# A change to a kernel

A Trainium2 kernel in raw Bass. Each change is traced through the code before it is run; then its result is given, and at the end why.

## The inputs

From the reference program:

~~~python
kernel_name = 'mk_flamingo_gated_d2_seqx_r8_fbb3c4'
~~~

The reference program's inputs, by name, type and shape:

~~~text
x: float32 [16, 128, 256]
ctx_2048: float32 [16, 128, 256]
g_xattn: float32 [2]
g_ffn: float32 [2]
L0_ffn_W_syn: float32 [1024, 256]
L0_ffn_b_syn: float32 [1024]
L0_ffn_W_out: float32 [256, 1024]
L0_ffn_b_out: float32 [256]
L0_ffn_gamma: float32 [256]
L0_ffn_beta: float32 [256]
L1_xattn_ssm_kernel: float32 [16, 256]
L1_xattn_D: float32 [16]
L1_ffn_gate_w: float32 [64, 256]
L1_ffn_w_gate_up: float32 [64, 352, 256]
L1_ffn_w_down: float32 [64, 256, 176]
L1_ffn_ws_gate_up: float32 [704, 256]
L1_ffn_ws_down: float32 [256, 352]
~~~

## The kernel

This version passes the check below. Parts that the changes do not touch are left out, as marked.

~~~python
import concourse.bass as bass
from concourse import mybir
from contextlib import ExitStack
def build(nc, x, ctxn, ctxT, ctxH, toep, gates_in, wsynT, woutT, bsyn, bout, gamma, beta, ssm_D,
          gateT, wexp, wd1, wsgu, wsd, out):
    f32, bf16, i32, u32 = mybir.dt.float32, mybir.dt.bfloat16, mybir.dt.int32, mybir.dt.uint32
    ALU = mybir.AluOpType
    ACT = mybir.ActivationFunctionType
    AX = mybir.AxisListType
    P = 128
    NT = 16
    D = 256
# ... lines 13 to 24 left out
    T = NT * P
    E = 64
    K = 6
    F = 176
    F1 = F - P
    GU = 368
    CAP = 256
    ROW = 272
    CT, CE, CW = D, D + 1, D + 1 + K
    FS = [(0, P), (P, P), (2 * P, 96)]
    FSH = 352
    MAXB = 96
    NPAIR = NT // 2
    xs_rows = nc.dram_tensor("xs_rows", (E * T + P, ROW), f32, kind="Internal").ap()
    rows_v = xs_rows[0:E * T, :].rearrange("(e c) d -> e c d", c=T)
    acc = [nc.dram_tensor(f"acc{i}", (T + 2 * P, D), f32, kind="Internal").ap() for i in range(2)]
    with ExitStack() as ctx:
        def sb(name, shape, dt=f32):
            return ctx.enter_context(nc.sbuf_tensor(name, shape, dt))
        def sem(name):
            return ctx.enter_context(nc.semaphore(name))
        X = sb("X", [P, NT, D])
        Z = sb("Z", [P, NT * N])
# ... lines 48 to 51 left out
        H2 = sb("H2", [P, NT, D])
# ... lines 53 to 62 left out
        ctx_s = sb("ctx_s", [P, 2, D])
# ... lines 64 to 67 left out
        hs = sb("hs", [P, 2, D])
        hTs = sb("hTs", [P, 2, 2, P])
        bsyn_b = sb("bsyn_b", [P, N])
        bout_b = sb("bout_b", [P, D])
        gam_b = sb("gam_b", [P, D])
        bet_b = sb("bet_b", [P, D])
        D_b = sb("D_b", [P, NH])
        ident = sb("ident", [P, P])
# ... lines 76 to 99 left out
        up = sb("up", [P, NT], u32); dn = sb("dn", [P, NT], u32)
# ... lines 101 to 106 left out
        bad_i = sb("bad_i", [P, 1], i32)
        H = Z[:, 0:NT * ROW].rearrange("p (t d) -> p t d", t=NT)
        back = [b.rearrange("p (t d) -> p t d", t=NT) for b in (qT[:, :, :, :].rearrange("p l b i -> p (l b i)"), Z[:, 0:NT * D])]
# ... lines 110 to 112 left out
        sil0 = H2f[:, 3072:3584].rearrange("p (a t) -> p a t", a=2)
        sil1 = H2f[0:F1, 3584:4096].rearrange("p (a t) -> p a t", a=2)
        qTf = qT[:, :, :, :].rearrange("p l b i -> p (l b i)")
        hid0 = qTf[:, 0:512].rearrange("p (a t) -> p a t", a=2)
        hid1 = qTf[:, 512:1024].rearrange("p (a t) -> p a t", a=2)
        xs_sb = Z[:, 8448:8448 + 8 * ROW].rearrange("p (a b d) -> p a b d", a=4, b=2)
        w_sb = Z[:, 10624:10624 + 4 * (2 * GU + D)].rearrange("p (a f) -> p a f", a=4)
        xT = qTf[:, 2176:2176 + 1024].rearrange("p (a k t) -> p a k t", a=2, k=2)
        wtf = wt[:, :, :].rearrange("p a n -> p (a n)")
        wsgu_sb = wtf[:, 0:2 * 2 * FSH].rearrange("p (k f) -> p k f", k=2)
        wgu_sb = w_sb[:, :, 0:2 * GU].rearrange("p a (k f) -> p a k f", k=2)
        wd0_sb = w_sb[:, :, 2 * GU:2 * GU + D]
        wd1_sb = wtf[:, 1408:1408 + 4 * D].rearrange("p (a d) -> p a d", a=4)
        hidf = hidden[:, :, :].rearrange("p a n -> p (a n)")
        oh = hidf[:, 0:4 * K * E].rearrange("p (a q k e) -> p a q k e", a=2, q=2, k=K)
        hidTf = hidT[:, :, :].rearrange("p a n -> p (a n)")
        prod = hidTf[:, 0:2 * K * E].rearrange("p (q k e) -> p q k e", q=2, k=K)
        y_sb = hidTf.rearrange("p (a b d) -> p a b d", a=4, b=2)
        hst = hidTf[:, 1024:1024 + 4 * D].rearrange("p (a q d) -> p a q d", a=2, q=2)
        fill = sb("fill", [P, 2, ROW])
        wsd_sb = sb("wsd_sb", [P, 3, D])
# ... lines 134 to 148 left out
        e6 = sb("e6", [P, 2, 2, K])
# ... lines 150 to 154 left out
        slotf = sb("slotf", [P, 2, K])
        slot = sb("slot", [P, NT, K], i32)
        wsel = sb("wsel", [P, 4, 2, K])
        wtok = sb("wtok", [P, 8, 2])
        toki = sb("toki", [P, 8, 2], i32)
        cnt_f = sb("cnt_f", [E, P])
        nb_i = sb("nb_i", [E, P], i32)
        nb_j = sb("nb_j", [E, P], i32)
        nb_b = sb("nb_b", [E, P], bf16)
        ov_s = sb("ov_s", [P, 12])
        ov_w = sb("ov_w", [P, 3, E])
        ov_c = sb("ov_c", [P, 2, E])
        bvals = sb("bvals", [P, 3, P])
        rows_f = sb("rows_f", [P, 3, P])
        gidx = sb("gidx", [P, P], i32)
        gvalid = sb("gvalid", [P, P])
# ... lines 171 to 177 stand in the diff
        pT, pA, pC, pY = banks[0:2], banks[2:4], banks[4:6], banks[6:8]
        r_turn, r_log = banks[0], [banks[1], banks[7]]
        s_up, s_y = banks[2:5], banks[5:7]
        junk = qT[:, :, :, :].rearrange("p l b i -> p (l b i)").bitcast(bf16).rearrange("p (t n) -> p t n", n=N)
        ajunk = hh[:, :, :].rearrange("p a n -> p (a n)").bitcast(bf16).rearrange("p (t n) -> p t n", n=N)
        x_in = [sem(f"x_in{c}") for c in range(4)]
        small_in = sem("small_in")
        wraw_in = sem("wraw_in")
        consts = sem("consts")
        w_ready = sem("w_ready")
        wabs_ready = sem("wabs_ready")
# ... lines 189 to 262 left out
        guA_done = sem("guA_done")
        guC_done = sem("guC_done")
        silA_done = sem("silA_done")
        silC_done = sem("silC_done")
        y_done = sem("y_done")
        y_ready = sem("y_ready")
        tok_ready = sem("tok_ready")
        nb_ready = sem("nb_ready")
        ov_done = sem("ov_done")
        bval_ready = sem("bval_ready")
        brow_done = sem("brow_done")
# ... lines 274 to 283 stand in the diff
        o_silu = sem("o_silu")
        o_hid = sem("o_hid")
        o_y = sem("o_y")
        o_yr = sem("o_yr")
# ... lines 288 to 294 stand in the diff
        xs_in = [sem(f"xs_in{s}") for s in range(4)]
        ctx_in = [sem("ctx_in0"), sem("ctx_in1")]
        head_in = [sem("head_in0"), sem("head_in1")]
        tick = {n: sem("tick_" + n) for n in ("pool", "dve", "sp", "pe", "act")}
        def alone(eng, name):
            eng.sem_inc(tick[name], 1)
        def there(t):
            return type(t) is not int or 0 <= t < NT
        def later(t):
            return type(t) is not int or t >= 2
        EARLY, LATE = 6, NT - 2
# ... lines 306 to 317 left out
        def _(sp):
# ... lines 319 to 331 left out
            with sp.Fori(1, NT // 2) as i:
                for par in range(2):
# ... lines 334 to 336 left out
                    alone(sp, "sp")
# ... lines 338 to 343 left out
            with sp.Fori(1, NH // 2) as i:
                for par in range(2):
# ... lines 346 to 348 left out
                    alone(sp, "sp")
# ... lines 350 to 355 left out
            def load_weights(e, s, done):
                sp.dma_start(w_sb[:, s, :], wexp[e]).then_inc(done, 16)
                sp.dma_start(wd1_sb[0:F1, s, :], wd1[e]).then_inc(done, 16)
            def load_rows(e, s):
                sp.dma_start(xs_sb[:, s].rearrange("p b d -> p (b d)"),
                             rows_v[e, 0:CAP, :].rearrange("(p b) d -> p (b d)", b=2)).then_inc(xs_in[s], 16)
            sp.wait_ge(o3_ready, 2 * NH)
            sp.wait_ge(wd1_zero, 1)
            for s in range(4):
                load_weights(s, s, w_in[s])
            sp.wait_ge(scattered, 16 * NT * K)
            for s in range(4):
                load_rows(s, s)
            with sp.Fori(1, E // 4) as i:
                for s in range(4):
                    e = 4 * i + s
                    sp.wait_ge(tok_ready, e - 3)
                    sp.wait_ge(y_done, e - 3)
# ... lines 374 to 392 stand in the diff
                             acc[0][c * 4 * P:(c + 1) * 4 * P, :].rearrange("(t p) d -> p t d", p=P)).then_inc(back_in[c], 16)
            for c in range(4):
                if c < 3:
                    sp.wait_ge(sum_done, c + 1)
                else:
                    sp.wait_ge(sum3_step, 2)
                sp.dma_start(out[4 * c:4 * c + 4].rearrange("t p d -> p t d"), X[:, 4 * c:4 * c + 4, :]).then_inc(out_done, 16)
            sp.wait_ge(out_done, 64)
        @block.gpsimd
        def _(pool):
            pool.memset(ident[:, :], 0.0)
# ... lines 404 to 408 left out
            pool.affine_select(out=ident[:, :], in_=ident[:, :], compare_op=ALU.not_equal, fill=1.0,
# ... lines 410 to 419 left out
            pool.memset(fill[:, :, :], 0.0).then_inc(p_step, 1)
            pool.wait_ge(p_step, 2)
            pool.affine_select(out=tri[:, :], in_=tri[:, :], compare_op=ALU.is_gt, fill=0.0,
                               base=0, pattern=[[1, P]], channel_multiplier=-1)
            pool.affine_select(out=trii[:, :], in_=trii[:, :], compare_op=ALU.is_ge, fill=0.0,
                               base=0, pattern=[[1, E]], channel_multiplier=-1)
            for t_, base, pat, cm in ((iota_e, 0, [[1, E]], 0), (iota_row, 0, [[T, E]], 0), (pid, 0, [[0, 1]], 1),
                                      (dump, E * T, [[0, 1]], 1)):
                pool.iota(t_[:, :], pattern=pat, base=base, channel_multiplier=cm, allow_small_or_imprecise_dtypes=True)
            pow_input(0)
            def pow_tile(t, ready, done):
                pool.wait_ge(ready, t + 1)
                alone(pool, "pool")
                pool.tensor_tensor(rstd[:, bass.ds(t, 1)], mv[:, t, 1:2], neghalf[:, 0:1], ALU.pow).then_inc(done, 1)
# ... lines 434 to 443 left out
            for a_ in acc:
                for c in range(T // P // 8):
                    pool.dma_start(a_[8 * c * P:8 * (c + 1) * P, :].rearrange("(p r) d -> p r d", r=8),
                                   fill[:, 0:1, 0:D].to_broadcast([P, 8, D])).then_inc(zeroed, 16)
                pool.dma_start(a_[T:T + 2 * P, :].rearrange("(p r) d -> p r d", r=2),
                               fill[:, 0:1, 0:D].to_broadcast([P, 2, D])).then_inc(zeroed, 16)
            pool.wait_ge(zeroed, 16 * 6)
            pool.iota(fill[:, :, CT:CT + 1], pattern=[[P, 2], [0, 1]], base=T, channel_multiplier=1,
                      allow_small_or_imprecise_dtypes=True).then_inc(c_done, 1)
            pool.wait_ge(c_done, 1)
            with pool.Fori(0, E) as i:
                pool.dma_start(rows_v[i, 0:CAP, :].rearrange("(p b) d -> p (b d)", b=2),
                               fill[:, :, :].rearrange("p b d -> p (b d)")).then_inc(filled, 16)
# ... lines 457 to 479 left out
            pool.memset(wd1_sb[:, :, :], 0.0).then_inc(wd1_zero, 1)
            pool.iota(H[:, :, CT:CT + 1], pattern=[[P, NT], [0, 1]], base=0, channel_multiplier=1, allow_small_or_imprecise_dtypes=True)
            pool.memset(H[:, :, CW + K:ROW], 0.0).then_inc(c_done, 1)
            pool.wait_ge(prod_done, NH)
            pool.memset(hid1[:, :, :], 0.0).then_inc(hid1_zero, 1)
# ... lines 485 to 487 left out
            pool.wait_ge(filled, 16 * E)
            for i in range(NPAIR // 2):
                for par in range(2):
                    u = 2 * i + par
                    pool.wait_ge(slots_ready, u + 1)
                    for q in range(2):
                        for k in range(K):
                            pool.indirect_dma_start(
                                out=xs_rows[:, :],
                                out_offset=bass.IndirectOffsetOnAxis(ap=slot[:, 2 * u + q, k:k + 1], axis=0),
# ... lines 498 to 509 stand in the diff
                alone(pool, "pool")
                if not (first and g < 2):
                    pool.wait_ge(added[s % 2], 32 * turn)
                    alone(pool, "pool")
                for j in range(2):
                    pool.indirect_dma_start(
                        out=acc[s % 2][:, :], out_offset=bass.IndirectOffsetOnAxis(ap=toki[:, g, j:j + 1], axis=0),
                        in_=y_sb[:, s, j, :], in_offset=None, compute_op=ALU.add).then_inc(added[s % 2], 16)
            for g in range(8):
                add_rows(0, g, True)
# ... lines 520 to 540 stand in the diff
            pool.tensor_tensor(X[:, 12:16, :], X[:, 12:16, :], back[0][:, 12:16, :], ALU.add).then_inc(sum3_step, 1)
        @block.tensor
        def _(pe):
            pe.wait_ge(consts, 1)
            def scores(b, par):
                pe.wait_ge(ctx_in[par], 16 * (b - par) + 32)
                pe.wait_ge(qn_ready, b + 1)
                if later(b):
                    pe.wait_ge(attn_ready, b - 1)
                for e in range(2):
                    m = pe.matmul(psum[:, par, e * D:(e + 1) * D], ctx_s[:, par, e * P:(e + 1) * P], qn[:, par, :],
                                  start=True, stop=True)
                m.then_inc(sc_done, 1)
            def mix(b, par):
# ... lines 555 to 558 left out
                for e in range(2):
                    m = pe.matmul(psum[:, 2, 0:D], vTs[:, par, e, :], attn[:, par, e, :], start=(e == 0), stop=(e == 1))
                m.then_inc(pv_done, 1)
            def turn(b, par):
# ... lines 563 to 565 left out
                for k in range(2):
                    m = pe.transpose(psum[:, 3, k * P:(k + 1) * P], hs[:, par, k * P:(k + 1) * P], ident[:, :])
# ... lines 568 to 594 left out
            def turn_hidden(b, par):
# ... lines 596 to 598 left out
                for c in range(8):
                    m = pe.transpose(psum[:, 2 + 2 * par + c // 4, (c % 4) * P:(c % 4 + 1) * P],
                                     hidden[:, par, c * P:(c + 1) * P], ident[:, :])
                m.then_inc(hidT_full, 1)
            def project(b, par):
# ... lines 604 to 606 left out
                for c in range(8):
                    m = pe.matmul(psum[:, par, 0:D], hidT[:, par, c * P:(c + 1) * P], wout[:, c, :], start=(c == 0), stop=(c == 7))
                m.then_inc(o_done, 1)
            def turn_q(b, par):
# ... lines 611 to 613 left out
                for k in range(2):
                    m = pe.transpose(psum[:, 6 + par, k * P:(k + 1) * P], hs[:, par, k * P:(k + 1) * P], ident[:, :])
# ... lines 616 to 637 left out
            def sum_queries(h, par):
                pe.wait_ge(halves_ready, h + 1)
                for l in range(2):
                    for s in range(HD // 2):
                        m = pe.matmul(psum[:, 4 * par + l, OS:OS + P], ident[:, :],
# ... lines 643 to 655 left out
            for b in range(NT):
                if b >= 4:
                    pe.wait_ge(x3_done, b - 3)
                for l in range(2):
                    m = pe.transpose(psum[:, b % 4, l * P:(l + 1) * P], OT[:, l, b, :], ident[:, :])
# ... lines 661 to 669 left out
            def logits(u, par):
                pe.wait_ge(h_ready, u + 1)
                for q in range(2):
                    for k in range(2):
                        m = pe.transpose(r_turn[:, k * CAP + q * P:k * CAP + (q + 1) * P],
                                         hst[:, par, q, k * P:(k + 1) * P], ident[:, :])
                m.then_inc(rT_full, 1)
                pe.wait_ge(rT_ready, u + 1)
                for q in range(2):
                    for k in range(2):
                        m = pe.matmul(r_log[par][:, E * q:E * q + E], xT[:, par, k, q * P:(q + 1) * P],
                                      gate_sb[:, k, :], start=(k == 0), stop=(k == 1))
                m.then_inc(logits_done, 1)
            def rank_and_share(u, par):
# ... lines 684 to 686 left out
                for c, (f0, fw) in enumerate(FS):
                    for g in range(2):
                        for k in range(2):
                            m = pe.matmul(s_up[c][0:fw, g * CAP:(g + 1) * CAP],
                                          wsgu_sb[:, k, g * FSH + f0:g * FSH + f0 + fw],
                                          xT[:, par, k, :], start=(k == 0), stop=(k == 1))
                    m.then_inc(sgu_done, 1)
                pe.wait_ge(shid_ready, 3 * u + 3)
                for j in range(2):
                    for c, (f0, fw) in enumerate(FS):
                        m = pe.matmul(s_y[par][:, j * D:(j + 1) * D], shid[0:fw, par, c, j * P:(j + 1) * P],
# ... lines 698 to 709 left out
            pe.matmul(pT[0][0:E, 0:P], macc[:, 0, :], ones[:, :], start=True, stop=True)
            pe.matmul(pT[0][:, P:P + E], ones[:, :], macc[:, 0, :], start=True, stop=True).then_inc(load_done, 1)
            pe.wait_ge(nb_ready, 1)
            pe.matmul(pT[1][:, 0:E], nb_b[:, :], trii[:, :], start=True, stop=True)
            pe.matmul(pT[1][:, E:2 * E], nb_b[:, :], tri[0:E, 0:E], start=True, stop=True).then_inc(ov_done, 1)
            pe.wait_ge(bval_ready, 1)
            for v in range(3):
                m = pe.matmul(pY[0][:, v * P:(v + 1) * P], bvals[:, v, :], ident[:, :], start=True, stop=True)
            m.then_inc(brow_done, 1)
            pe.wait_ge(ov_ready, 1)
            def transposes(i, s, first):
# ... lines 721 to 724 left out
                for j in range(2):
                    for k in range(2):
                        m = pe.transpose(pT[par][:, k * CAP + j * P:k * CAP + (j + 1) * P],
                                         xs_sb[:, s, j, k * P:(k + 1) * P], ident[:, :])
                m.then_inc(xT_full, 1)
            def up(i, s, first):
# ... lines 731 to 735 left out
                for g in range(2):
                    for k in range(2):
                        m = pe.matmul(pA[par][:, g * CAP:(g + 1) * CAP], wgu_sb[:, s, k, g * P:(g + 1) * P],
                                      xT[:, par, k, :], start=(k == 0), stop=(k == 1))
                m.then_inc(guA_done, 1)
                for k in range(2):
                    m = pe.matmul(pC[par][0:GU - 2 * P, 0:CAP], wgu_sb[:, s, k, 2 * P:GU],
                                  xT[:, par, k, :], start=(k == 0), stop=(k == 1))
                m.then_inc(guC_done, 1)
            def down(i, s):
                e, par = 4 * i + s, s % 2
                pe.wait_ge(xhid_ready, e + 1)
                for j in range(2):
                    pe.matmul(pY[par][:, j * D:(j + 1) * D], hid0[:, par, j * P:(j + 1) * P],
                              wd0_sb[:, s, :], start=True, stop=False)
                    m = pe.matmul(pY[par][:, j * D:(j + 1) * D], hid1[:, par, j * P:(j + 1) * P],
                                  wd1_sb[:, s, :], start=False, stop=True)
                m.then_inc(y_done, 1)
# ... lines 754 to 758 left out
            transposes(0, 2, False)
            up(0, 1, True)
            down(0, 0)
            transposes(0, 3, False)
            up(0, 2, False)
            down(0, 1)
            with pe.Fori(1, E // 4) as i:
                for s in range(4):
                    transposes(i, s, False)
                    up(i - (s == 0), (s - 1) % 4, False)
                    down(i - (s < 2), (s - 2) % 4)
# ... lines 770 to 794 stand in the diff
                                (bet_b, beta, D), (D_b, ssm_D, NH)):
                act.dma_start(dst[:, :], bc(src, n)).then_inc(small_in, 16)
            act.wait_ge(small_in, 96)
            act.activation(tg[:, :], gates[:, :], ACT.Tanh).then_inc(tg_ready, 1)
            def soft(b, par):
                act.wait_ge(smax_ready, b + 1)
                if later(b):
                    act.wait_ge(pv_done, b - 1)
                for e in range(2):
                    m = act.activation(attn[:, par, e, :], psum[:, par, e * D:(e + 1) * D], ACT.Exp,
                                       bias=nsmax[:, par, e:e + 1], scale=1.0 / 16, accum_out=asum[:, par, e:e + 1])
                m.then_inc(attn_ready, 1)
            def evac_h(b, par):
# ... lines 808 to 810 left out
                act.activation(hTs[:, par], psum[:, 3, 0:D].rearrange("p (k c) -> p k c", k=2), ACT.Copy).then_inc(hT_ready, 1)
# ... lines 812 to 818 left out
            for r in range(ROUNDS):
                act.wait_ge(thr_ready, r + 1)
                with act.Fori(NTD, NT) as t:
                    m = act.activation(ajunk[:, t - NTD, :], z[:, t, :], ACT.Sign, bias=nthr[:, bass.ds(t, 1)],
                                       accum_out=cnt[:, bass.ds(t, 1)])
# ... lines 824 to 826 left out
            for half in range(2):
                with act.Fori(NTD, NT) as t:
                    if half == 0:
                        m = act.activation(junk[:, t - NTD, :], z[:, t, :], ACT.Relu, bias=hib[:, bass.ds(t, 1)], scale=-BIG)
                    else:
                        m = act.activation(junk[:, t - NTD, :], junk[:, t - NTD, :], ACT.Sign, accum_out=below[:, bass.ds(t, 1)])
# ... lines 833 to 835 left out
            def evac_hidden(b, par):
# ... lines 837 to 839 left out
                act.activation(hidT[:, par, :].rearrange("p (a n) -> p a n", a=2), psum[:, 2 + 2 * par:4 + 2 * par, :],
                               ACT.Copy).then_inc(hidT_ready, 1)
            def evac_q(b, par):
                act.wait_ge(qT_full, b + 1)
                act.activation(qT[:, :, b, :], psum[:, 6 + par, 0:D].rearrange("p (k c) -> p k c", k=2), ACT.Copy).then_inc(qT_ready, 1)
# ... lines 845 to 850 left out
            def keep_sums(h, par):
                for l in range(2):
                    act.wait_ge(osum_done, 2 * h + l + 1)
                    act.activation(OT[:, l, :, bass.ds(h * HD, HD)],
                                       psum[:, 4 * par + l, OS:OS + P].rearrange("p (b j) -> p b j", j=HD), ACT.Copy).then_inc(o3_ready, 1)
# ... lines 856 to 858 left out
            def evac_x(u, par):
                act.wait_ge(rT_full, u + 1)
                act.activation(xT[:, par], r_turn[:, :].rearrange("p (k c) -> p k c", k=2), ACT.Copy).then_inc(rT_ready, 1)
            def exponents(u, par):
                act.wait_ge(negmax_ready, u + 1)
                for q in range(2):
                    act.activation(e64[:, par, q], lg[:, par, q], ACT.Exp, bias=negmax[:, par, q:q + 1],
                                   accum_out=sum64[:, par, q:q + 1])
                    m = act.activation(e6[:, par, q], top8[:, par, q, 0:K], ACT.Exp, bias=negmax[:, par, q:q + 1])
                m.then_inc(exp_done, 1)
            def shared_silu(u, par):
                for c, (f0, fw) in enumerate(FS):
                    act.wait_ge(sgu_done, 3 * u + c + 1)
                    act.activation(ssil[0:fw, par, c], s_up[c][0:fw, 0:CAP], ACT.Silu).then_inc(ssilu_done, 1)
# ... lines 873 to 883 left out
            def evac(e, par, first):
# ... lines 885 to 887 left out
                act.activation(xT[:, par], pT[par][:, :].rearrange("p (k c) -> p k c", k=2), ACT.Copy).then_inc(xT_ready, 1)
            def silu(e, par, first):
# ... lines 890 to 892 left out
                act.activation(sil0[:, par], pA[par][:, 0:CAP], ACT.Silu).then_inc(silA_done, 1)
                act.wait_ge(guC_done, e + 1)
                act.activation(sil1[:, par], pC[par][0:F1, 0:CAP], ACT.Silu).then_inc(silC_done, 1)
            evac(0, 0, True)
            evac(1, 1, True)
            silu(0, 0, True)
            evac(2, 0, False)
            silu(1, 1, True)
            evac(3, 1, False)
            silu(2, 0, False)
            with act.Fori(1, E // 2 - 1) as i:
                evac(2 * i + 2, 0, False)
                silu(2 * i + 1, 1, False)
                evac(2 * i + 3, 1, False)
# ... lines 907 to 919 stand in the diff
            def link(ins):
                v["k"] += 1
                ins.then_inc(v_step, 1)
                dve.wait_ge(v_step, v["at"] + v["k"])
            def tiles(lo_, hi_, per, body):
                start = v["at"] + v["k"]
                with dve.Fori(lo_, hi_) as i:
                    v["at"], v["k"] = start + (i - lo_) * per, 0
                    body(i)
                    assert v["k"] == per, (v["k"], per)
# ... lines 930 to 935 left out
            def moments(src, t, signal):
                alone(dve, "dve")
                link(dve.bn_stats(stats[:, 0, :], src))
                alone(dve, "dve")
                link(dve.bn_aggr(mvt[:, 0, :], stats[:, 0, :]))
                dve.tensor_tensor(mv[:, t, :], mvt[:, 0, :], eps2[:, :], ALU.add).then_inc(signal, 1)
            def input_moments(c):
                dve.wait_ge(x_in[c], 16)
                alone(dve, "dve")
                run(4 * c, 4 * c + 4, lambda t: dve.bn_stats(stats[:, t, :], X[:, t, :]))
                alone(dve, "dve")
# ... lines 947 to 957 left out
            def weight_scales():
# ... lines 959 to 962 left out
                link(dve.tensor_scalar(wsc[:, :], psum[:, 7, 0:2], 1.0 / (D * N), None, ALU.mult))
# ... lines 964 to 971 left out
            def query(b, par):
# ... lines 973 to 976 left out
                dve.tensor_scalar(qn[:, par, :], X[:, b, :], mv[:, b, 0:1], rstd[:, bass.ds(b, 1)], ALU.subtract, ALU.mult).then_inc(qn_ready, 1)
# ... lines 978 to 988 left out
            def add1(b, par):
                dve.wait_ge(pv_done, b + 1)
                m = dve.scalar_tensor_tensor(X[:, b, :], psum[:, 2, 0:D], tg[:, 0:1], X[:, b, :], ALU.mult, ALU.add)
# ... lines 992 to 994 left out
            def norm_h(b, par):
# ... lines 996 to 999 left out
                dve.tensor_scalar(hs[:, par, :], X[:, b, :], mv[:, b, 0:1], rstd[:, bass.ds(b, 1)], ALU.subtract, ALU.mult).then_inc(hs_ready, 1)
# ... lines 1001 to 1040 left out
            def count(t, at):
                return dve.tensor_scalar(junk[:, t, :], z[:, t, :], at[:, bass.ds(t, 1)], 0.0, ALU.is_ge, ALU.add,
                                         accum_out=cnt[:, bass.ds(t, 1)])
# ... lines 1044 to 1084 left out
            for t in range(NT):
# ... lines 1086 to 1088 left out
                alone(dve, "dve")
# ... lines 1090 to 1099 left out
            link(dve.tensor_tensor(m9s[:, :, :], iota9[:, None, :].to_broadcast([P, NT, 9]), t1[:, :, None].to_broadcast([P, NT, 9]), ALU.is_equal))
# ... lines 1101 to 1104 left out
            n_bad = dve.value_load(bad_i[0:1, 0:1], min_val=0, max_val=P)
            with dve.If(n_bad > 0):
                with dve.Fori(0, NT) as t:
# ... lines 1108 to 1111 left out
                    for q in range((TOPK - 1) // 8):
                        alone(dve, "dve")
# ... lines 1114 to 1116 left out
                        alone(dve, "dve")
# ... lines 1118 to 1120 left out
                    alone(dve, "dve")
# ... lines 1122 to 1124 left out
                    dve.tensor_copy(thr[:, bass.ds(t, 1)], m8[:, 0, (TOPK - 1) % 8:(TOPK - 1) % 8 + 1]).then_inc(p_step, 1)
# ... lines 1126 to 1129 left out
            def make_hidden(b, par):
                if later(b):
                    dve.wait_ge(hidT_full, b - 1)
                dve.scalar_tensor_tensor(hidden[:, par, :], z[:, b, :], thr[:, bass.ds(b, 1)], z[:, b, :], ALU.is_ge, ALU.mult).then_inc(hid_ready, 1)
            def residual(b, par):
                dve.wait_ge(o_done, b + 1)
                dve.wait_ge(h2b_done, b + 1)
                link(dve.scalar_tensor_tensor(H2[:, b, :], psum[:, par, 0:D], wsc[:, 1:2], H2[:, b, :], ALU.mult, ALU.add))
                moments(H2[:, b, :], b, var3_ready)
            def add2(b):
                dve.wait_ge(rstd3_ready, b + 1)
                link(dve.scalar_tensor_tensor(H2[:, b, :], H2[:, b, :], mv[:, b, 0:1], gam_b[:, :], ALU.subtract, ALU.mult))
                link(dve.scalar_tensor_tensor(X[:, b, :], H2[:, b, :], rstd[:, bass.ds(b, 1)], X[:, b, :], ALU.mult, ALU.add))
                moments(X[:, b, :], b, var4_ready)
            def query3(b, par):
# ... lines 1145 to 1147 left out
                dve.tensor_scalar(hs[:, par, :], X[:, b, :], mv[:, b, 0:1], rstd[:, bass.ds(b, 1)], ALU.subtract, ALU.mult).then_inc(qs_ready, 1)
# ... lines 1149 to 1158 left out
            def diag(h, par, i, first):
# ... lines 1160 to 1162 left out
                dve.scalar_tensor_tensor(tdiag[:, par, :], ident[:, :], D_b[:, bass.ds(h, 1)], toep_s[:, par, 0, :], ALU.mult, ALU.add).then_inc(tdiag_ready, 1)
            def times_q(h, par):
# ... lines 1165 to 1168 left out
                for d in range(HD):
                    n = HD - d
                    y = Y[:, :, :, at:at + n]
                    q0 = qT[:, :, :, bass.ds(h * HD, n)].rearrange("p l (g b) i -> p (l g) b i", g=2)
                    m = dve.tensor_tensor(R[:, :, :, d:HD, d], y, q0, ALU.mult)
                    if d:
                        q1 = qT[:, :, :, bass.ds(h * HD + d, n)].rearrange("p l (g b) i -> p (l g) b i", g=2)
# ... lines 1176 to 1191 left out
            def x3_stats(b):
                dve.wait_ge(x3_done, b + 1)
                alone(dve, "dve")
                dve.bn_stats(stats[:, b, :], X[:, b, :]).then_inc(stats_done, 1)
            def x3_moments(g):
                dve.wait_ge(stats_done, 4 * g + 4)
                alone(dve, "dve")
# ... lines 1199 to 1203 left out
            for b in range(NT):
                dve.wait_ge(o3T_done, b + 1)
                dve.scalar_tensor_tensor(X[:, b, :], psum[:, b % 4, 0:D], tg[:, 2:3], X[:, b, :], ALU.mult, ALU.add).then_inc(x3_done, 1)
# ... lines 1207 to 1215 left out
            def normalise(u, par):
                for q in range(2):
                    dve.tensor_scalar(hst[:, par, q, :], X[:, 2 * u + q, :], mv[:, 2 * u + q, 0:1], rstd[:, bass.ds(2 * u + q, 1)], ALU.subtract, ALU.mult)
                    m = dve.tensor_scalar(H[:, 2 * u + q, 0:D], X[:, 2 * u + q, :], mv[:, 2 * u + q, 0:1], rstd[:, bass.ds(2 * u + q, 1)], ALU.subtract, ALU.mult)
                m.then_inc(h_ready, 1)
            def choose(u, par):
                dve.wait_ge(logits_done, u + 1)
                link(dve.tensor_copy(lg[:, par], r_log[par][:, 0:2 * E].rearrange("p (q e) -> p q e", q=2)))
                alone(dve, "dve")
# ... lines 1225 to 1230 left out
                for q in range(2):
                    dve.tensor_copy(H[:, 2 * u + q, CE:CE + K], idxf[:, par, q, 0:K])
                for q in range(2):
                    m = dve.tensor_tensor(oh[:, par, q], iota_e[:, None, :].to_broadcast([P, K, E]),
                                          idxf[:, par, q, 0:K, None].to_broadcast([P, K, E]), ALU.is_equal)
                link(m)
                dve.tensor_reduce(mask[:, par], oh[:, par].rearrange("p q k e -> p q e k"), AX.X, ALU.max).then_inc(mask_ready, 1)
            def place(u, par):
# ... lines 1239 to 1242 left out
                for q in range(2):
                    dve.tensor_scalar(H[:, 2 * u + q, CW:CW + K], e6[:, par, q, :], den[:, q, 0:1], tg[:, 3:4], ALU.mult, ALU.mult)
# ... lines 1245 to 1249 left out
                for q in range(2):
                    m = dve.tensor_tensor(prod[:, q], oh[:, par, q], posr[:, q, None, :].to_broadcast([P, K, E]), ALU.mult)
# ... lines 1252 to 1256 left out
            def shared_hidden(u, par):
                for c, (f0, fw) in enumerate(FS):
                    dve.wait_ge(ssilu_done, 3 * u + c + 1)
                    dve.tensor_tensor(shid[0:fw, par, c], ssil[0:fw, par, c], s_up[c][0:fw, CAP:2 * CAP], ALU.mult).then_inc(shid_ready, 1)
            def shared_out(u, par):
                dve.wait_ge(sy_done, u + 1)
                for j in range(2):
                    m = dve.scalar_tensor_tensor(X[:, 2 * u + j, :], s_y[par][:, j * D:(j + 1) * D], tg[:, 3:4], X[:, 2 * u + j, :], ALU.mult, ALU.add)
# ... lines 1265 to 1282 left out
            link(dve.tensor_copy(cnt_f[:, :], pT[0][0:E, 0:P]))
            dve.tensor_copy(ov_c[:, 0, :], pT[0][:, P:P + E])
            link(dve.tensor_scalar(nb_i[:, :], cnt_f[:, :], float(-(CAP + 1 - P)), 0.0, ALU.add, ALU.max))
            link(dve.tensor_scalar(nb_j[:, :], nb_i[:, :], 7, None, ALU.logical_shift_right))
            dve.tensor_copy(nb_b[:, :], nb_j[:, :]).then_inc(nb_ready, 1)
            dve.wait_ge(ov_done, 1)
            link(dve.tensor_copy(ov_c[:, 1, :], pT[1][:, E:2 * E]))
            link(dve.tensor_scalar(ov_w[:, 0, :], pT[1][:, 0:E], pid[:, 0:1], 0.0, ALU.is_le, ALU.add, accum_out=ov_s[:, 0:1]))
            link(dve.tensor_scalar(ov_s[:, 1:2], ov_s[:, 0:1], float(E - 1), None, ALU.min))
            link(dve.scalar_tensor_tensor(ov_w[:, 1, :], iota_e[:, :], ov_s[:, 1:2], ov_c[:, 0, :], ALU.is_equal, ALU.mult, accum_out=ov_s[:, 2:3]))
            link(dve.scalar_tensor_tensor(ov_w[:, 2, :], iota_e[:, :], ov_s[:, 1:2], ov_c[:, 1, :], ALU.is_equal, ALU.mult, accum_out=ov_s[:, 3:4]))
            dve.tensor_scalar(ov_s[:, 5:6], ov_s[:, 1:2], float(T), None, ALU.mult)
            link(dve.tensor_scalar(ov_s[:, 4:5], ov_s[:, 3:4], pid[:, 0:1], -float(P), ALU.subtract, ALU.mult))
            link(dve.tensor_scalar(ov_s[:, 6:7], ov_s[:, 4:5], ov_s[:, 5:6], float(CAP), ALU.add, ALU.add))
            link(dve.tensor_scalar(ov_s[:, 8:9], ov_s[:, 2:3], -1.0, 0.0, ALU.add, ALU.max))
            link(dve.tensor_tensor(ov_s[:, 7:8], ov_s[:, 8:9], ov_s[:, 5:6], ALU.add))
            for r, c in enumerate((6, 7, 1)):
                m = dve.tensor_scalar(bvals[:, r, :], ident[:, :], 0.0, ov_s[:, c:c + 1], ALU.mult, ALU.add)
            m.then_inc(bval_ready, 1)
            dve.wait_ge(brow_done, 1)
            link(dve.tensor_copy(rows_f[:, :, :], pY[0][:, 0:3 * P].rearrange("p (v b) -> p v b", v=3)))
            link(dve.tensor_scalar(rows_f[:, 0, :], rows_f[:, 0, :], pid[:, 0:1], None, ALU.add))
            dve.tensor_tensor(gvalid[:, :], rows_f[:, 0, :], rows_f[:, 1, :], ALU.is_le)
            link(dve.tensor_scalar(gpad[:, :], rows_f[:, 0, :], dump[:, 0:1], -1.0, ALU.subtract, ALU.mult))
            link(dve.tensor_tensor(gpad[:, :], gpad[:, :], gvalid[:, :], ALU.mult))
# ... lines 1308 to 1320 stand in the diff
                dve.wait_ge(xs_in[s], 16 * (2 * i + g // 4) + 16)
                for j in range(2):
                    dve.scalar_tensor_tensor(wsel[:, s, j, :], xs_sb[:, s, j, CE:CE + K], iota_e[:, bass.ds(e, 1)],
                                             xs_sb[:, s, j, CW:CW + K], ALU.is_equal, ALU.mult, accum_out=wtok[:, g, j:j + 1])
                dve.tensor_copy(toki[:, g, :], xs_sb[:, s, :, CT]).then_inc(tok_ready, 1)
            def expert_hidden(e, par, first):
                if not first:
                    dve.wait_ge(y_done, e - 1)
                dve.wait_ge(silA_done, e + 1)
                dve.tensor_tensor(hid0[:, par], sil0[:, par], pA[par][:, CAP:2 * CAP], ALU.mult)
                dve.wait_ge(silC_done, e + 1)
                dve.tensor_tensor(hid1[0:F1, par], sil1[:, par], pC[par][64:64 + F1, 0:CAP], ALU.mult).then_inc(xhid_ready, 1)
            def weigh(i, g, first):
                e, s, par, turn = 8 * i + g, g % 4, g % 2, 4 * i + g // 2
                dve.wait_ge(tok_ready, e + 1)
                dve.wait_ge(y_done, e + 1)
                if not (first and g < 4):
                    dve.wait_ge(added[par], 32 * turn - 32)
                for j in range(2):
                    m = dve.tensor_scalar(y_sb[:, s, j, :], pY[par][:, j * D:(j + 1) * D], wtok[:, g, j:j + 1], None, ALU.mult)
# ... lines 1341 to 1345 left out
                    expert_hidden(g - 1, (g - 1) % 2, g < 3)
                if g >= 2:
                    weigh(0, g - 2, True)
            with dve.Fori(1, E // 8) as i:
                for g in range(8):
                    weights(i, g)
                    expert_hidden(8 * i + g - 1, (g - 1) % 2, False)
                    if g < 2:
                        weigh(i - 1, g + 6, False)
                    else:
                        weigh(i, g - 2, False)
# ... lines 1357 to 1381 stand in the diff
            for c in range(3):
                xc = X[:, 4 * c:4 * c + 4, :]
                dve.wait_ge(back_in[c], 16)
                dve.tensor_tensor(xc, xc, back[0][:, 4 * c:4 * c + 4, :], ALU.add).then_inc(sum_done, 1)
def kernel(**inputs):
    import numpy as np
    import concourse.bacc as bacc
    from concourse.bass_utils import run_bass_kernel_spmd
    def toeplitz(k):
        p = np.concatenate([np.zeros((16, 128), k.dtype), k], 1)
# ... lines 1392 to 1404 left out
    arrays = {
# ... lines 1406 to 1411 left out
        "wsynT": a["L0_ffn_W_syn"].T,
        "woutT": a["L0_ffn_W_out"].T,
# ... lines 1414 to 1422 left out
        "wsd": a["L1_ffn_ws_down"].T,
# ... lines 1424 to 1431 left out
~~~

## The check

Each version is built for the chip and then run in the instruction-level simulator with its race detector on. The run must end, and the outputs must be finite and agree with the reference within bounds. A version can fail by a data race, a semaphore race, a deadlock, NaN or inf, wrong values, a read of memory that it has not written, or a refusal by the build. The simulator fills memory that was never written with NaN and refuses most reads of bytes that still belong to an earlier tile.

## Change 1, to the kernel above

~~~diff
--- before.py
+++ after.py
@@ -171,7 +171,8 @@
         gpad = sb("gpad", [P, P])
         eb_i = sb("eb_i", [1, 2, P], i32)
         nov_i = sb("nov_i", [P, 1], i32)
-        gcol = sb("gcol", [P, 1], i32)
+        nov_j = sb("nov_j", [P, 1], i32)
+        gcol = sb("gcol", [P, 2], i32)
         ovcol = sb("ovcol", [P, 2])
         psum = ctx.enter_context(nc.psum_tensor("psum", [P, 8, 512], f32))
         banks = [psum[:, i, :] for i in range(8)]
@@ -274,10 +275,11 @@
         ov_ready = sem("ov_ready")
         padded = sem("padded")
         gcol_ready = sem("gcol_ready")
-        o_w = sem("o_w")
+        o_w = [sem("o_w0"), sem("o_w1")]
         o_col = sem("o_col")
         o_tok = sem("o_tok")
-        o_x = sem("o_x")
+        o_x = [sem("o_x0"), sem("o_x1")]
+        o_free = sem("o_free")
         o_T = sem("o_T")
         o_Tr = sem("o_Tr")
         o_gu = sem("o_gu")
@@ -288,7 +290,8 @@
         o_add = sem("o_add")
         zeroed = sem("zeroed")
         sum_done = sem("sum_done")
-        sum3_step, early_in = sem("sum3_step"), sem("early_in")
+        sum3_step = sem("sum3_step")
+        early_in = [sem(f"early_in{c}") for c in range(4)]
         back_in = [sem(f"back_in{c}") for c in range(4)]
         added = [sem(f"added{q}") for q in range(2)]
         w_in = [sem(f"w_in{s}") for s in range(4)]
@@ -374,19 +377,25 @@
                     load_rows(e, s)
                     load_weights(e, s, w_in[s])
             sp.wait_ge(ov_ready, 1)
-            sp.wait_ge(tok_ready, E - 3)
-            sp.wait_ge(y_done, E - 3)
-            n = sp.value_load(nov_i[0:1, 0:1], min_val=1, max_val=MAXB)
+            sp.wait_ge(tok_ready, E - 2)
+            sp.wait_ge(y_done, E - 2)
+            n = sp.value_load(nov_i[0:1, 0:1], min_val=1, max_val=MAXB // 2)
             with sp.Fori(0, n) as b:
-                e = sp.value_load(eb_i[0:1, 0, bass.ds(b, 1)], min_val=0, max_val=E - 1)
-                row = sp.value_load(eb_i[0:1, 1, bass.ds(b, 1)], min_val=0, max_val=E * T - P)
-                sp.wait_ge(o_yr, b + 1)
-                alone(sp, "sp")
-                sp.dma_start(xs_sb[:, 0, 0, :], xs_rows[bass.ds(row, P), :]).then_inc(o_x, 16)
-                load_weights(e, 0, o_w)
-            sp.wait_ge(o_yr, n + 1)
+                for j in range(2):
+                    e = sp.value_load(eb_i[0:1, 0, bass.ds(2 * b + j, 1)], min_val=0, max_val=E - 1)
+                    row = sp.value_load(eb_i[0:1, 1, bass.ds(2 * b + j, 1)], min_val=0, max_val=E * T)
+                    if j == 0:
+                        sp.wait_ge(o_yr, 2 * b + 1)
+                        alone(sp, "sp")
+                    sp.dma_start(xs_sb[:, j, 0, :], xs_rows[bass.ds(row, P), :]).then_inc(o_x[j], 16)
+                    load_weights(e, j, o_w[j])
+            sp.wait_ge(added[1], 32 * (E // 2))
+            for c in range(4):
+                sp.dma_start(back[1][:, 4 * c:4 * c + 4, :],
+                             acc[1][c * 4 * P:(c + 1) * 4 * P, :].rearrange("(t p) d -> p t d", p=P)).then_inc(early_in[c], 16)
+            sp.wait_ge(o_yr, 2 * n + 1)
             alone(sp, "sp")
-            sp.wait_ge(o_add, 16 * n)
+            sp.wait_ge(o_add, 32 * n)
             alone(sp, "sp")
             for c in range(4):
                 sp.dma_start(back[0][:, 4 * c:4 * c + 4, :],
@@ -498,12 +507,13 @@
                                 in_=H[:, 2 * u + q, :], in_offset=None).then_inc(scattered, 16)
             pool.wait_ge(ov_ready, 1)
             pool.wait_ge(scattered, 16 * NT * K)
-            n = pool.value_load(nov_i[0:1, 0:1], min_val=1, max_val=MAXB)
+            n = pool.value_load(nov_i[0:1, 0:1], min_val=1, max_val=MAXB // 2)
             with pool.Fori(0, n) as b:
                 pool.wait_ge(gcol_ready, b + 1)
                 alone(pool, "pool")
-                pool.indirect_dma_start(out=xs_rows[:, :], out_offset=bass.IndirectOffsetOnAxis(ap=gcol[:, 0:1], axis=0),
-                                        in_=fill[:, 0, :], in_offset=None).then_inc(padded, 16)
+                for j in range(2):
+                    pool.indirect_dma_start(out=xs_rows[:, :], out_offset=bass.IndirectOffsetOnAxis(ap=gcol[:, j:j + 1], axis=0),
+                                            in_=fill[:, j, :], in_offset=None).then_inc(padded, 16)
             def add_rows(i, g, first):
                 e, s, turn = 8 * i + g, g % 4, 4 * i + g // 2
                 pool.wait_ge(y_ready, e + 1)
@@ -520,21 +530,19 @@
             with pool.Fori(1, E // 8) as i:
                 for g in range(8):
                     add_rows(i, g, False)
-            pool.wait_ge(o_w, 32)
-            pool.wait_ge(o_w, 32)
-            pool.wait_ge(added[1], 32 * (E // 2))
-            pool.dma_start(back[1][:, :, :], acc[1][0:T, :].rearrange("(t p) d -> p t d", p=P)).then_inc(early_in, 16)
             pool.wait_ge(added[0], 32 * (E // 2))
             with pool.Fori(0, n) as b:
-                pool.wait_ge(o_yr, b + 2)
-                alone(pool, "pool")
-                pool.indirect_dma_start(
-                    out=acc[0][:, :], out_offset=bass.IndirectOffsetOnAxis(ap=toki[:, 0, 0:1], axis=0),
-                    in_=y_sb[:, 0, 0, :], in_offset=None, compute_op=ALU.add).then_inc(o_add, 16)
-                pool.wait_ge(o_add, 16 * b + 16)
-                alone(pool, "pool")
+                for j in range(2):
+                    pool.wait_ge(o_yr, 2 * b + j + 2)
+                    alone(pool, "pool")
+                    pool.indirect_dma_start(
+                        out=acc[0][:, :], out_offset=bass.IndirectOffsetOnAxis(ap=toki[:, j, 0:1], axis=0),
+                        in_=y_sb[:, j, 0, :], in_offset=None, compute_op=ALU.add).then_inc(o_add, 16)
+                    pool.wait_ge(o_add, 32 * b + 16 * j + 16)
+                    alone(pool, "pool")
+                pool.sem_inc(o_free, 1)
             pool.wait_ge(base_ready, NPAIR)
-            pool.wait_ge(early_in, 16)
+            pool.wait_ge(early_in[3], 16)
             pool.tensor_tensor(X[:, 12:16, :], X[:, 12:16, :], back[1][:, 12:16, :], ALU.add).then_inc(sum3_step, 1)
             pool.wait_ge(sum3_step, 1)
             pool.wait_ge(back_in[3], 16)
@@ -770,25 +778,28 @@
             up(E // 4 - 1, 3, False)
             down(E // 4 - 1, 2)
             down(E // 4 - 1, 3)
-            n = pe.value_load(nov_i[0:1, 0:1], min_val=1, max_val=MAXB)
+            n = pe.value_load(nov_i[0:1, 0:1], min_val=1, max_val=MAXB // 2)
             with pe.Fori(0, n) as b:
-                pe.wait_ge(o_x, 16 * b + 16)
-                for k in range(2):
-                    m = pe.transpose(pT[0][:, k * P:(k + 1) * P], xs_sb[:, 0, 0, k * P:(k + 1) * P], ident[:, :])
-                m.then_inc(o_T, 1)
-                pe.wait_ge(o_w, 32 * b + 32)
-                pe.wait_ge(o_Tr, b + 1)
-                for g in range(2):
+                for j in range(2):
+                    pe.wait_ge(o_x[j], 16 * b + 16)
                     for k in range(2):
-                        pe.matmul(pA[0][:, g * P:(g + 1) * P], wgu_sb[:, 0, k, g * P:(g + 1) * P],
-                                  xT[:, 0, k, 0:P], start=(k == 0), stop=(k == 1))
-                for k in range(2):
-                    m = pe.matmul(pC[0][0:GU - 2 * P, 0:P], wgu_sb[:, 0, k, 2 * P:GU],
-                                  xT[:, 0, k, 0:P], start=(k == 0), stop=(k == 1))
-                m.then_inc(o_gu, 1)
-                pe.wait_ge(o_hid, b + 1)
-                pe.matmul(pY[0][:, 0:D], hid0[:, 0, 0:P], wd0_sb[:, 0, :], start=True, stop=False)
-                pe.matmul(pY[0][:, 0:D], hid1[:, 0, 0:P], wd1_sb[:, 0, :], start=False, stop=True).then_inc(o_y, 1)
+                        m = pe.transpose(pT[j][:, k * P:(k + 1) * P], xs_sb[:, j, 0, k * P:(k + 1) * P], ident[:, :])
+                    m.then_inc(o_T, 1)
+                for j in range(2):
+                    pe.wait_ge(o_w[j], 32 * b + 32)
+                    pe.wait_ge(o_Tr, 2 * b + j + 1)
+                    for g in range(2):
+                        for k in range(2):
+                            pe.matmul(pA[j][:, g * P:(g + 1) * P], wgu_sb[:, j, k, g * P:(g + 1) * P],
+                                      xT[:, j, k, 0:P], start=(k == 0), stop=(k == 1))
+                    for k in range(2):
+                        m = pe.matmul(pC[j][0:GU - 2 * P, 0:P], wgu_sb[:, j, k, 2 * P:GU],
+                                      xT[:, j, k, 0:P], start=(k == 0), stop=(k == 1))
+                    m.then_inc(o_gu, 1)
+                for j in range(2):
+                    pe.wait_ge(o_hid, 2 * b + j + 1)
+                    pe.matmul(pY[j][:, 0:D], hid0[:, j, 0:P], wd0_sb[:, j, :], start=True, stop=False)
+                    pe.matmul(pY[j][:, 0:D], hid1[:, j, 0:P], wd1_sb[:, j, :], start=False, stop=True).then_inc(o_y, 1)
         @block.scalar
         def _(act):
             for dst, src, n in ((gates, gates_in, 4), (bsyn_b, bsyn, N), (bout_b, bout, D), (gam_b, gamma, D),
@@ -907,13 +918,15 @@
                 silu(2 * i + 2, 0, False)
             silu(E - 1, 1, False)
             act.wait_ge(ov_ready, 1)
-            n = act.value_load(nov_i[0:1, 0:1], min_val=1, max_val=MAXB)
+            n = act.value_load(nov_i[0:1, 0:1], min_val=1, max_val=MAXB // 2)
             with act.Fori(0, n) as b:
-                act.wait_ge(o_T, b + 1)
-                act.activation(xT[:, 0, :, 0:P], pT[0][:, 0:CAP].rearrange("p (k c) -> p k c", k=2), ACT.Copy).then_inc(o_Tr, 1)
-                act.wait_ge(o_gu, b + 1)
-                act.activation(sil0[:, 0, 0:P], pA[0][:, 0:P], ACT.Silu)
-                act.activation(sil1[:, 0, 0:P], pC[0][0:F1, 0:P], ACT.Silu).then_inc(o_silu, 1)
+                for j in range(2):
+                    act.wait_ge(o_T, 2 * b + j + 1)
+                    act.activation(xT[:, j, :, 0:P], pT[j][:, 0:CAP].rearrange("p (k c) -> p k c", k=2), ACT.Copy).then_inc(o_Tr, 1)
+                for j in range(2):
+                    act.wait_ge(o_gu, 2 * b + j + 1)
+                    act.activation(sil0[:, j, 0:P], pA[j][:, 0:P], ACT.Silu)
+                    act.activation(sil1[:, j, 0:P], pC[j][0:F1, 0:P], ACT.Silu).then_inc(o_silu, 1)
         @block.vector
         def _(dve):
             v = {"at": 0, "k": 0}
@@ -1308,13 +1321,15 @@
             link(dve.tensor_tensor(gidx[:, :], gpad[:, :], rows_f[:, 0, :], ALU.add))
             dve.tensor_copy(eb_i[:, 0, :], rows_f[0:1, 2, :])
             dve.tensor_copy(eb_i[:, 1, :], rows_f[0:1, 0, :])
-            dve.tensor_scalar(nov_i[:, :], pT[1][:, E - 1:E], 1.0, None, ALU.max).then_inc(ov_ready, 1)
+            link(dve.tensor_scalar(nov_j[:, :], pT[1][:, E - 1:E], 1.0, 1.0, ALU.max, ALU.add))
+            dve.tensor_scalar(nov_i[:, :], nov_j[:, :], 1, None, ALU.logical_shift_right).then_inc(ov_ready, 1)
             dve.wait_ge(ov_ready, 1)
-            n = dve.value_load(nov_i[0:1, 0:1], min_val=1, max_val=MAXB)
-            dve.memset(ovcol[:, 1:2], 0.0).then_inc(o_yr, 1)
+            n = dve.value_load(nov_i[0:1, 0:1], min_val=1, max_val=MAXB // 2)
+            dve.memset(ovcol[:, 0:1], 0.0).then_inc(o_yr, 1)
+            dve.memset(ovcol[:, 1:2], 0.0).then_inc(o_free, 1)
             with dve.Fori(0, n) as b:
-                dve.tensor_copy(gcol[:, :], gidx[:, bass.ds(b, 1)]).then_inc(gcol_ready, 1)
-                dve.wait_ge(padded, 16 * b + 16)
+                dve.tensor_copy(gcol[:, :], gidx[:, bass.ds(2 * b, 2)]).then_inc(gcol_ready, 1)
+                dve.wait_ge(padded, 32 * b + 32)
                 alone(dve, "dve")
             def weights(i, g):
                 e, s = 8 * i + g, g % 4
@@ -1357,25 +1372,28 @@
             expert_hidden(E - 1, 1, False)
             weigh(E // 8 - 1, 6, False)
             weigh(E // 8 - 1, 7, False)
-            dve.wait_ge(added[0], 32 * (E // 2))
+            dve.wait_ge(added[0], 32 * (E // 2) - 32)
+            dve.wait_ge(added[1], 32 * (E // 2) - 32)
             with dve.Fori(0, n) as b:
-                dve.tensor_copy(ovcol[:, 0:1], rows_f[:, 2, bass.ds(b, 1)]).then_inc(o_col, 1)
-                dve.wait_ge(o_x, 16 * b + 16)
+                dve.tensor_copy(ovcol[:, :], rows_f[:, 2, bass.ds(2 * b, 2)]).then_inc(o_col, 1)
                 dve.wait_ge(o_col, b + 1)
-                alone(dve, "dve")
-                dve.scalar_tensor_tensor(wsel[:, 0, 0, :], xs_sb[:, 0, 0, CE:CE + K], ovcol[:, 0:1],
-                                         xs_sb[:, 0, 0, CW:CW + K], ALU.is_equal, ALU.mult, accum_out=wtok[:, 0, 0:1])
-                dve.tensor_copy(toki[:, 0, 0:1], xs_sb[:, 0, 0, CT:CT + 1]).then_inc(o_tok, 1)
-                dve.wait_ge(o_silu, b + 1)
-                dve.tensor_tensor(hid0[:, 0, 0:P], sil0[:, 0, 0:P], pA[0][:, P:2 * P], ALU.mult)
-                dve.tensor_tensor(hid1[0:F1, 0, 0:P], sil1[:, 0, 0:P], pC[0][64:64 + F1, 0:P], ALU.mult).then_inc(o_hid, 1)
-                dve.wait_ge(o_tok, b + 1)
-                dve.wait_ge(o_y, b + 1)
-                dve.tensor_scalar(y_sb[:, 0, 0, :], pY[0][:, 0:D], wtok[:, 0, 0:1], None, ALU.mult).then_inc(o_yr, 1)
-                dve.wait_ge(o_add, 16 * b + 16)
-                alone(dve, "dve")
-            dve.wait_ge(early_in, 16)
+                for j in range(2):
+                    dve.wait_ge(o_x[j], 16 * b + 16)
+                    dve.wait_ge(o_free, b + 1)
+                    alone(dve, "dve")
+                    dve.scalar_tensor_tensor(wsel[:, j, 0, :], xs_sb[:, j, 0, CE:CE + K], ovcol[:, j:j + 1],
+                                             xs_sb[:, j, 0, CW:CW + K], ALU.is_equal, ALU.mult, accum_out=wtok[:, j, 0:1])
+                    dve.tensor_copy(toki[:, j, 0:1], xs_sb[:, j, 0, CT:CT + 1]).then_inc(o_tok, 1)
+                for j in range(2):
+                    dve.wait_ge(o_silu, 2 * b + j + 1)
+                    dve.tensor_tensor(hid0[:, j, 0:P], sil0[:, j, 0:P], pA[j][:, P:2 * P], ALU.mult)
+                    dve.tensor_tensor(hid1[0:F1, j, 0:P], sil1[:, j, 0:P], pC[j][64:64 + F1, 0:P], ALU.mult).then_inc(o_hid, 1)
+                for j in range(2):
+                    dve.wait_ge(o_tok, 2 * b + j + 1)
+                    dve.wait_ge(o_y, 2 * b + j + 1)
+                    dve.tensor_scalar(y_sb[:, j, 0, :], pY[j][:, 0:D], wtok[:, j, 0:1], None, ALU.mult).then_inc(o_yr, 1)
             for c in range(3):
+                dve.wait_ge(early_in[c], 16)
                 xc = X[:, 4 * c:4 * c + 4, :]
                 m = dve.tensor_tensor(xc, xc, back[1][:, 4 * c:4 * c + 4, :], ALU.add)
             link(m)
~~~

### Trace

1. The hunks, in order.
 - Allocations: new `nov_j`; `gcol` grows from [P,1] to [P,2].
 - Semaphores: `o_w`, `o_x` become pairs, `early_in` becomes four, and `o_free` is new.
 - SP: the tail waits become E-2; two overflow blocks load per trip, into slots 0 and 1. The `back[1]` load moves here in four chunks.
 - Pool: two padding scatters per trip; overflow adds for j=0,1, then `sem_inc(o_free)`. Its `o_w`, `added[1]` waits and `back[1]` load go.
 - PE: banks `pT[j]`, `pA[j]`, `pC[j]`, `pY[j]`.
 - ACT: `xT`, `sil0`, `sil1` indexed by j.
 - DVE: n becomes a pair count; `gcol`, `ovcol` take two columns; waits on `added[0..1]`, `o_free`, `early_in[c]`.

2. Is the pair count right? `nov_j = max(total,1)+1`, then a shift right by 1. Totals 0, 1, 2, 3 give n = 1, 1, 1, 2. The shift has the form of the `nb_j` line (i32 in, i32 out), and `link` orders it after `nov_j`. With n at most 48 the last column is 95, inside the 128 columns of `gidx`, `rows_f` and `eb_i`.

3. What does an odd total load as its extra block? Block p=total gets expert 63 and row 63T + 256 + 128*nb63. For count 2048, nb = 1919>>7 = 14, so the row is 64T = E*T. `xs_rows` has E*T+P rows, so `max_val=E * T` stays in bounds. No row of that block satisfies `gvalid`, so all its rows are padded before being read. Zero weights then add zero to dump rows of `acc`. This closes for ordinary counts.

4. First loads into slots 0 and 1. Experts 60 and 61 used them last. `tok_ready >= 62` and `y_done >= 62` cover expert 61's row reads and weight reads. For trip 1, SP waits `o_yr >= 3`: the memset plus both y writes of trip 0. Both y writes follow both `o_y` waits, so the PE reads of `w_sb` and `xs_sb` are over. Middle trip b=5 waits 11 = 1+2*5. After the loop, 2n+1 matches.

5. `y_sb[:,0:2]`, `toki[:,0:2]` at overflow trip 0. DVE waits both `added` for 32*32-32 = 992, the 31st expert of each parity: 60 and 61. Could DMAs of expert 62 fill that count early? Pool waits `added[0] >= 32*31` before issuing 62's adds, so no. `toki[:,0]` and `toki[:,1]` served 56 and 57, which are older.

6. `o_free`. The DVE memset gives 1; Pool gives one per trip after `o_add >= 32b+32`. Trip 0 waits 1, trip 1 waits 2. Could Pool's increment meet the first wait? Pool needs `o_yr >= 3`, produced by DVE only past that wait. It closes. The Pool increment is a sequencer operation, but it follows a wait for the DMAs' full counts, so it does not signal early.

7. PSUM.
 - `pT[j]` rewrite in trip b+1 is behind `o_x[j]`, hence behind both previous y writes.
 - `pA[1]`, `pC[1]` at trip 0 follow the `xhid_ready` wait of `down(E // 4 - 1, 3)`.
 - `pY[0]` at trip 0 follows `o_hid >= 1`, which DVE gives after `weigh(..., 7)`.
 - Simultaneous work of PE, ACT and DVE for different j lies in different banks; within one j each reader waits for the writer. No bank conflict is found.

8. `ovcol`. Its copy in trip b+1 follows the `o_tok` waits of trip b, and its own wait is `o_col >= b+1`. The two memsets completed long before, since DVE waited on later increments of its own (`tok_ready`).

9. The early load. SP waits `added[1] >= 1024`, then writes Z columns 0..4095. `xs_sb` starts at 8448 and `w_sb` at 10624, so live slots are untouched; H's scatter reads ended with SP's `scattered` wait. DVE waits `early_in[c]`, Pool waits `early_in[3]`. Nothing SP waits for depends on `early_in`, so no cycle forms.

10. The padding scatters. One trip now issues
`for j in range(2): pool.indirect_dma_start(out=xs_rows[:, :], ... ap=gcol[:, j:j + 1] ...).then_inc(padded, 16)`
with no wait between them. `gcol` reuse is fine: DVE waits `padded >= 32b+32`. Are the destination rows disjoint? `gpad = (dump - rows) * gvalid` and `gidx = gpad + rows`. A valid row therefore goes to `dump`, from `(dump, E * T, [[0, 1]], 1)`: row E*T+p, the same column for every block. For two real blocks, say counts 300 and 290 in two experts, block 0 has partitions 0..43 valid and block 1 has 0..33. Both DMAs write rows E*T+0 .. E*T+33, from `fill[:, 0, :]` and `fill[:, 1, :]`, whose CT columns differ (T+p, T+P+p).

11. Does anything order those two writes? In the old loop DVE waited for `padded` at `16 * b + 16` before the next column, so one scatter was in flight. Now both are. The Trainium skill's page "DMA: Bandwidth & Descriptors" states that two DMAs through one engine or queue are not ordered and that only the completion semaphore orders them. So this is an unordered write-write overlap in DRAM. `xs_rows` keeps only P dump rows, whereas `acc` has 2P and `fill` gives each b its own acc dump row, so that pair of in-flight adds is disjoint.

12. Would it be observable otherwise? The dump rows' values are not used in normal cases, so numbers stay right; only the race detector could object. The overlap needs at least two real overflow blocks. With total 0 or 1 the extra block has no valid row and the rows are disjoint. The mean load is 2048*6/64 = 192 against CAP 256, and the drawn routing is not printed. Existing unordered scatters and SP's `load_rows` beside the padding show that an indirect write cannot be charged with the whole tensor; whether it is charged with its actual rows is not shown.

13. Weighing. Semaphore counts, slots, banks and bounds all close. The one defect is step 10: two in-flight scatters sharing dump rows, given two or more overflow blocks. Pairing blocks makes sense only if overflow is common. The forecast is a data race on `xs_rows`, with a pass left possible if the detector does not resolve indirect rows or the inputs hardly overflow.

Verdict before the run: it fails with a data race (chance of passing: 48 in 100).

### Result

The version failed with a data race.

~~~text
RaceCondition: Single-core race (core 0)
WRITE(xs_rows) without proper synchronization with prior op WRITE(xs_rows) that updates padded to 16, but this WRITE only waited on padded >= 0. Both are SDMA packets (numbered per (queue, engine) ring, over the whole run, in the order their producers registered them): prior is packet #166 on SWDGE queue 0 (qPoolDynamic) engine 0; current is packet #167 on SWDGE queue 0 (qPoolDynamic) engine 0: same ring (engine 0), but no packet from #166 up to (not including) #167 carries DMB or WB, and a bit on the later packet itself orders nothing before it. Remedy: DMB or WB on the earlier packet (or one [cut]
Prior Instruction I-1042 :  PL DMACopy out=[dt.float32@xs_rows_set:[[272, 131200], [1, 272]]] in=[dt.float32@fill_set:[[544, 128], [1, 272]], dt.int32@gcol_set:[[2, 128], [1, 1]], R[Pool_last_index_1040]] queue=qPoolDynamic mode=Copy oob_is_err=True cce_op=AluOpType.bypass single_packet=False ant_dge_precooked=False  update:S[padded]+=16
Current Instruction I-1045 :  PL DMACopy out=[dt.float32@xs_rows_set:[[272, 131200], [1, 272]]] in=[dt.float32@fill_set+272:[[544, 128], [1, 272]], dt.int32@gcol_set+1:[[2, 128], [1, 1]], R[Pool_last_index_1043]] queue=qPoolDynamic mode=Copy oob_is_err=True cce_op=AluOpType.bypass single_packet=False ant_dge_precooked=False  update:S[padded]+=16
~~~

## Trying a fix

Steps 10 and 11 found it: packets #166 and #167 on engine 0 belong to the j = 0 and j = 1 padding scatters, I-1042 and I-1045. The second waited only for `padded >= 0`. Each scatter must land before the next is issued. The remedy text is cut.

~~~diff
--- before.py
+++ after.py
@@ -515,4 +515,6 @@
                     pool.indirect_dma_start(out=xs_rows[:, :], out_offset=bass.IndirectOffsetOnAxis(ap=gcol[:, j:j + 1], axis=0),
                                             in_=fill[:, j, :], in_offset=None).then_inc(padded, 16)
+                    pool.wait_ge(padded, 32 * b + 16 * j + 16)
+                    alone(pool, "pool")
             def add_rows(i, g, first):
                 e, s, turn = 8 * i + g, g % 4, 4 * i + g // 2
~~~

Pool now waits for counts 32b+16 and 32b+32, so the two scatters never overlap and shared dump rows do no harm. DVE's count of 32b+32 still holds, and no wait depends on a later Pool step, so no cycle forms. Separate dump rows would depend on how the detector charges indirect writes. The remaining risk is a later fault in the paired overflow loop, whose counts close on paper. Chance of passing: 85 in 100.

The patched version passed the check.

The pass confirms that ordering the two scatters of a trip removes the report and that no other fault stopped the run; the patched version was not run on a chip. The patch cures the fault and keeps the pairing. It gives up the overlap of the two scatters. The wait after j = 1 adds nothing between trips, since DVE's `dve.wait_ge(padded, 32 * b + 32)` already holds the next `gcol`. Separate dump rows per j were not tested.

## Why change 1 failed

The deciding rule, from the Trainium skill's page "DMA: Bandwidth & Descriptors", is that the order a kernel author has between two DMAs is a wait on the first one's completion semaphore. The message finds no such wait, and no barrier bit (DMB or WB) on the earlier packet either. Before the change, `dve.wait_ge(padded, 16 * b + 16)` kept one scatter in flight.

The missing order is real on a chip, but by the code the values survive. Both sources have zero weights, and their CT columns name only spare `acc` rows. A dump row is loaded only if the total is odd and expert 63 has at least 1921 rows, since (1921-129)>>7 = 14.

The trace in hindsight. Steps 10 and 11 decided it. In step 4, "Both y writes follow both `o_y` waits" is false: the j = 0 write follows only the first of them. Its conclusion holds, because the j = 1 write follows both and SP waits for that one too. Another sentence is false: step 9 says that nothing SP waits for depends on `early_in`, yet SP later waits on `sum_done` and `sum3_step`, which follow the `early_in` waits of DVE and Pool. Its conclusion holds, because SP issues the `early_in` loads before those waits.

Step 12 left open whether the checker resolves indirect rows and whether the inputs overflow. The race report, together with the passing kernel's back-to-back scatters on `scattered`, makes both likely: rows are resolved, and there are at least two real overflow blocks. The message does not print the rows.

The other new accesses (`o_free`, the slot reuse, the `early_in` chunks) stand unchanged in the patched version, so the simulator raised nothing against them. Steps 3, 5 and 12 recount correctly: 1919>>7 = 14, 32*32-32 = 992, 2048*6/64 = 192.

To carry over. When a loop that waited after each indirect scatter is changed to issue two per trip, work out the destination rows of both, including rows where masked lanes are dumped; if any row is shared, the first must be shown complete before the second is issued, for example by a completion wait, as between any two DMAs that write the same bytes.
